# A change to a kernel

A Trainium2 kernel in raw Bass. Each change is traced through the code before it is run; then its result is given, and at the end why.

## The inputs

From the reference program:

~~~python
kernel_name = 'mk_sandwich_d1_jaxref_r8_2d8a92'
~~~

The reference program's inputs, by name, type and shape:

~~~text
L0_attn_x: float32 [2, 1024, 128]
L0_attn_w_in: float32 [384, 128]
L0_attn_kernel_offsets: float32 [16, 16]
L0_attn_kernel_amplitudes: float32 [16, 16]
L0_attn_kernel_sharpness: float32 [16, 16]
L0_ffn_ln1_w: float32 [128]
L0_ffn_ln1_b: float32 [128]
L0_ffn_w_qkv: float32 [128, 384]
L0_ffn_w_proj: float32 [128, 128]
L0_ffn_ln2_w: float32 [128]
L0_ffn_ln2_b: float32 [128]
L0_ffn_gate_w: float32 [128, 8]
L0_ffn_gate_b: float32 [8]
L0_ffn_w1: float32 [8, 128, 512]
L0_ffn_w2: float32 [8, 512, 128]
~~~

## The kernel

This version passes the check below. Parts that the changes do not touch are left out, as marked.

~~~python
import concourse.bass as bass
from concourse import mybir
from contextlib import ExitStack
import numpy as np
def sandwich_kernel(nc, x, w_in, offsets, amplitudes, sharpness, ln1_w, ln1_b, w_qkv, w_proj,
                    ln2_w, ln2_b, gate_w, gate_b, w1, w2, out):
    fp32, bf16 = mybir.dt.float32, mybir.dt.bfloat16
    ALU, ACT, AX = mybir.AluOpType, mybir.ActivationFunctionType, mybir.AxisListType
    B, L, D = x.shape
    P = 128
    T = B * L
    TT = T // P
    H = offsets.shape[0]
    NK = offsets.shape[1]
    DH = D // H
    SCALE = float(np.float32(1.0) / np.sqrt(np.float32(DH)))
    EPS = 1e-5
    E, _, HID = w1.shape
    HC = HID // P
    U = B * H
    QB = L // P
    N = 512
    G = T // N
    TG = N // P
    LEAST = -3.0e38
    PAIRS = H // 2
    KR = 7 * DH
    QK_DMAS = 10
    SUM_LOADS = 5
    HP = P // 2
    NU = 2 * U
# ... lines 32 to 39 stand in the diff
    BODIES = -(-NS // 4)
    LAST = NS - 4 * (BODIES - 1)
# ... lines 42 to 48 left out
    bias_dram = nc.dram_tensor("bias_rows", (H, 2 * L), fp32, kind="Internal").ap()
    bp_dram = nc.dram_tensor("bias_parts", (H, 3, 2 * L), bf16, kind="Internal").ap()
    with ExitStack() as ctx:
        def sb(name, shape, dt=fp32):
            return ctx.enter_context(nc.sbuf_tensor(name, shape, dt))
        def sem(name):
            return ctx.enter_context(nc.semaphore(name))
# ... lines 56 to 59 left out
        q_rows = sb("q_rows", [P, SLOTS, L], bf16)
        k_rows = sb("k_rows", [P, SLOTS, L], bf16)
        minus = sb("minus", [3, L], bf16)
        halves = sb("halves", [P, TB])
        w_moe = sb("w_moe", [P, E, 2 * HID])
        bias_tab = w_moe[:, :, :].rearrange("p e w -> p (e w)")[:, 0:4 * TAW].rearrange("p (s c) -> p s c", s=4)
# ... lines 66 to 72 stand in the diff
        parts = side[:, 0:3 * L].bitcast(bf16).rearrange("p (s t n) -> p s t n", s=2, t=3)
        rest = side[:, 3 * L:5 * L].rearrange("p (r s n) -> p r s n", r=2, s=2)
        sums = side[:, 5 * L:6 * L]
        dens = side[0:H, 6 * L:7 * L]
# ... lines 77 to 83 left out
        at = [0]
# ... lines 85 to 93 left out
        in_tile = inside(TT * NS).rearrange("p (t j) -> p t j", t=TT)
        has_place = inside(TT * P // 2).bitcast(bf16).rearrange("p (t n) -> p t n", t=TT)
# ... lines 96 to 101 stand in the diff
        w_proj_sb = sb("w_proj_sb", [P, D])
        gate_w_sb = sb("gate_w_sb", [P, E])
# ... lines 104 to 109 left out
        ident_b = sb("ident_b", [P, P], bf16)
        order = sb("order", [P, E])
        stats = sb("stats", [P, TT, 6])
        meanvar = sb("meanvar", [P, TT, 2])
        rstd = sb("rstd", [P, TT])
# ... lines 115 to 122 stand in the diff
        gate = sb("gate", [P, TT, E])
        gate_max = sb("gate_max", [P, TT, 1])
        onehot = sb("onehot", [P, TT + 1, E], bf16)
        before = sb("before", [P, P], bf16)
# ... lines 127 to 144 left out
        place = sb("place", [P, TT, E])
# ... lines 146 to 153 left out
        expert_f = sb("expert_f", [P, NS])
        expert_u = sb("expert_u", [P, NS], mybir.dt.uint32)
# ... lines 156 to 163 stand in the diff
        bias_loaded = sem("bias_loaded")
        w_in_loaded = sem("w_in_loaded")
# ... lines 166 to 175 left out
        pick_ready = sem("pick_ready")
# ... lines 177 to 201 left out
        part_step = sem("part_step")
        parts_stored = sem("parts_stored")
# ... lines 204 to 221 stand in the diff
        mrow_loaded = [sem(f"mrow_loaded{s}") for s in range(2)]
        dens_mm = sem("dens_mm")
# ... lines 224 to 267 left out
        def stage_of(n):
            return n // U
# ... lines 270 to 275 left out
        PIECES = 4
        PT = TB // PIECES
        PW = PT * P
# ... lines 279 to 282 left out
        def beside(n, kb):
            for k, first in enumerate(FIRST):
                w = QB * (n - first) + kb
                if k:
                    if w == 3:
                        return "dens", k - 1
                    i = at_piece(w, 5)
                    if i is not None:
                        return "natural", PIECES * (k - 1) + i
                i = at_piece(w, 45)
                if i is not None:
                    return "turn", PIECES * k + i
                for half in range(2):
                    i = at_piece(w, 53 + STEP * half * PIECES)
                    if i is not None:
                        return "qk", PIECES * (2 * k + half) + i
                i = at_piece(w, 69)
                if i is not None:
                    return "v", PIECES * k + i
            if (n, kb) == (14, 5):
                return "fold", 0
            w = QB * (n - LATE) + kb
            if w == 3:
                return "dens", 2
            i = at_piece(w, 5)
            if i is not None:
                return "natural", 2 * PIECES + i
            for t, start in ((3, 13), (4, 45)):
                i = at_piece(w, start)
                if i is not None:
                    return "turn", PIECES * t + i
            i = at_piece(w, 21)
            if i is not None:
                return "proj", i
            if w == 53:
                return "gate", 0
            return None
        MAX_AT = 2
        b_order = [("max", 0)]
        for n in range(NU):
            for kb in range(QB):
                b_order += [("exp", 2 * (QB * n + kb)), ("exp", 2 * (QB * n + kb) + 1)]
                if kb == MAX_AT and n + 1 < NU:
                    b_order.append(("max", n + 1))
# ... lines 327 to 339 stand in the diff
            i = b_place[what] - 3
            if i < 0:
                return None
            kind, k = b_order[i]
            done = {"exp": exp_done, "max": max_copied, "dens": natural_recip, "natural": natural_done, "turn": turned,
# ... lines 345 to 350 stand in the diff
        def sa_slot(i):
            return SA[i % 2]
        LN_A = (None, 2, 4)
        LN_X = (1, 3, 5)
        LN_LATE, LN_TAIL, LN_OUT = 6, 7, 8
# ... lines 356 to 364 left out
        def table_of(queue, n):
            row = bias_dram[head_of(n):head_of(n) + 1, 0:TAW]
            src = bass.AP(row.tensor, row.offset, [[1, P], [1, TAW]])
# ... lines 368 to 375 stand in the diff
                queue.wait_ge(parts_stored, 16 * 8 * (n // H + 1))
            one = [d[a][h:h + 1, 0, 0, b * L:(b + 1) * L] for d in (qp_dram, kp_dram)]
            last = kp_dram[a][h:h + 1, 2, :, b * L:(b + 1) * L]
            q_lo = qp_dram[a][h:h + 1, :, 0, b * L:(b + 1) * L]
            for f in halves_here:
                for r in range(2):
                    queue.dma_start(q_rows[f * HP + 3 * DH * r:f * HP + 3 * DH * (r + 1), slot, :],
                                    bass.AP(one[0].tensor, one[0].offset, [[T, 3 * DH], [1, L]])).then_inc(rows_loaded[slot], 16)
                queue.dma_start(q_rows[f * HP + 6 * DH:f * HP + KR, slot, :],
                                q_lo.rearrange("o d n -> (o d) n")).then_inc(rows_loaded[slot], 16)
                queue.dma_start(k_rows[f * HP:f * HP + 6 * DH, slot, :],
                                bass.AP(one[1].tensor, one[1].offset, [[T, 2 * DH], [0, 3], [1, L]])).then_inc(rows_loaded[slot], 16)
                queue.dma_start(k_rows[f * HP + 6 * DH:f * HP + KR, slot, :],
                                last.rearrange("o d n -> (o d) n")).then_inc(rows_loaded[slot], 16)
# ... lines 390 to 395 left out
        def _(sp):
# ... lines 397 to 417 left out
            def maxima_of(n):
                slot = n % 2
                sp.wait_ge(max_copied, n + 1)
                sp.dma_start(maxima_dram[slot], max_rows[:, slot, :]).then_inc(mrow_stored, 16)
                sp.wait_ge(mrow_stored, 16 * (n + 1))
                maxima = maxima_dram[slot].rearrange("(p q) c -> p (q c)", p=3)
                for f in range(2):
                    sp.dma_start(q_rows[f * HP + KR:f * HP + KR + 3, n % SLOTS, f * N:(f + 1) * N],
# ... lines 426 to 432 stand in the diff
                for slot in range(2):
                    sp.wait_ge(o_stored[slot], 16 * ((H // 2) * r + (heads + 1 - slot) // 2))
# ... lines 435 to 437 left out
                for c in range(4):
                    sp.dma_start(sums[0:heads * DH, c * W:(c + 1) * W],
                                 bass.AP(unit.tensor, unit.offset + VM * W * c,
                                         [[P * W, heads], [W, DH], [1, W]])).then_inc(sums_loaded, 16)
                sp.dma_start(dens[0:heads], bass.AP(unit.tensor, unit.offset + DH * W,
# ... lines 443 to 449 stand in the diff
                one = o_ring[DH:DH + 1, slot, :]
                sp.dma_start(dens[h:h + 1].rearrange("o (c w) -> o c w", c=4),
                             bass.AP(one.tensor, one.offset, [[VM * one.ap[0][0], 4], [1, W]])).then_inc(sums_loaded, 16)
# ... lines 453 to 462 left out
            for c in range(4):
                sp.dma_start(bias_dram[:, c * N:(c + 1) * N], bias_row[VM * c:VM * c + H, :]).then_inc(bias_stored, 16)
            store_parts(0, 1)
            rows_of(sp, 0, (0,))
            rows_of(sp, 1, (0,))
            sp.wait_ge(bias_split, 4)
            for c in range(4):
# ... lines 470 to 478 stand in the diff
            sp.dma_start(gate_w_sb[:], gate_w).then_inc(weights_loaded, 16)
            sp.dma_start(gate_b_sb[:], bass.AP(gate_b.tensor, gate_b.offset, [[0, P], [1, E]])).then_inc(weights_loaded, 16)
            for n, v in enumerate((ln1_w, ln1_b, ln2_w, ln2_b)):
                sp.dma_start(ln_par[:, n:n + 1], v.rearrange("(d o) -> d o", o=1)).then_inc(weights_loaded, 16)
            for n in range(NU):
                if n + 2 < U:
                    if n:
                        sp.wait_ge(exp_done, 2 * QB * n)
# ... lines 487 to 520 left out
        def _(pool):
            steps = [0]
            def chain(ins):
                steps[0] += 1
                ins.then_inc(pool_step, 1)
                pool.wait_ge(pool_step, steps[0])
# ... lines 527 to 535 left out
            chain(nc.gpsimd.affine_select(out=amp_sel[:], in_=amp_sel[:], compare_op=ALU.is_ge, fill=0.0, base=0,
                                          pattern=[[P, 2], [-NK, VM]], channel_multiplier=1))
            nc.gpsimd.affine_select(out=amp_sel[:], in_=amp_sel[:], compare_op=ALU.is_ge, fill=0.0,
                                    base=NK - 1, pattern=[[-P, 2], [NK, VM]], channel_multiplier=-1).then_inc(mask_ready, 1)
# ... lines 540 to 554 left out
            def normalise_twice(k, b, src, dst):
                ts = tiles(b)
                rstd_of(k, b)
                chain(nc.gpsimd.tensor_scalar(rstd_twice[:, ts], meanvar[:, ts, 1], 1.0 + EPS, EPS * EPS, ALU.mult, ALU.add))
                chain(nc.gpsimd.tensor_tensor(rstd_twice[:, ts], rstd_twice[:, ts], halves[:], ALU.pow))
                apply(k, b, rstd_twice, src, dst)
            rstd_of(0, 0)
# ... lines 562 to 571 stand in the diff
            nc.gpsimd.tensor_tensor(bias_rest, bias_row, bias_parts[:, 0, :], ALU.subtract).then_inc(bias_split, 1)
            pool.wait_ge(bias_split, 2)
            nc.gpsimd.tensor_copy(bias_parts[:, 1, :], bias_rest).then_inc(bias_split, 1)
            pool.wait_ge(bias_split, 3)
# ... lines 576 to 590 stand in the diff
                nc.gpsimd.tensor_tensor(mid, m, hi, ALU.subtract).then_inc(split_step, 1)
# ... lines 592 to 597 stand in the diff
                hi, mid, lo = (parts[:, s, t, cols] for t in range(3))
# ... lines 599 to 621 left out
            chain(nc.gpsimd.affine_select(out=before[:], in_=ones_b[:], compare_op=ALU.is_gt, fill=0.0, base=0,
                                          pattern=[[1, P]], channel_multiplier=-1))
            chain(nc.gpsimd.memset(lower[:], 1.0))
            chain(nc.gpsimd.affine_select(out=lower[:], in_=lower[:], compare_op=ALU.is_gt, fill=0.0, base=0,
                                          pattern=[[1, E], [-1, E]], channel_multiplier=0))
            for dst, pattern, base, per_row in ((tile_start, [[P, NS + 1]], 0, 0), (tile_no, [[1, NS]], 0, 0),
                                                (next_tile_no, [[1, TT]], 1, 0), (row_no, [[0, 1]], 0, 1),
                                                (col_no, [[1, P]], 0, 0), (spare_no, [[P, NS]], P + T, 1)):
                chain(nc.gpsimd.iota(dst[:], pattern, base=base, channel_multiplier=per_row,
                                     allow_small_or_imprecise_dtypes=True))
            pool.sem_inc(moe_consts_ready, 1)
            for n in range(NU):
# ... lines 634 to 639 stand in the diff
                    if k and p == 2:
# ... lines 641 to 680 left out
        def _(act):
# ... lines 682 to 688 left out
            for t in range(2):
                act.wait_ge(bias_sq, t + 1)
                nc.scalar.activation(bias_e[:, t, :], bias_e[:, t, :], ACT.Exp,
                                     scale=neg_sharp[:, t:t + 1]).then_inc(bias_exp, 1)
            for gi in range(2):
# ... lines 694 to 698 left out
                for s in range(2):
                    act.wait_ge(part_rest, 2 * gi + s + 1)
                    nc.scalar.copy(parts[:, s, 1, cols], rest[:, gi, s, :]).then_inc(part_mid, 1)
            for gi in range(2):
                act.wait_ge(first_v, gi + 1)
                nc.scalar.copy(v_nat[:, group(gi), :], bank[:, gi, :].rearrange("p (t d) -> p t d", t=TG)).then_inc(v_copied, 1)
            act.wait_ge(bias_stored, 16 * 4)
            row = bias_dram[0:1, 0:TAW]
            for lo, hi, landed in ((0, L, tab_first), (L, TAW, tab_loaded[0])):
                act.dma_start(bias_tab[:, 0, lo:hi], bass.AP(row.tensor, row.offset + lo, [[1, P], [1, hi - lo]])).then_inc(landed, 16)
                if lo == 0:
                    rows_of(act, 0, (1,))
            rows_of(act, 1, (1,))
# ... lines 712 to 720 stand in the diff
                    act.wait_ge(mrow_stored, 16 * (n - 1))
                nc.scalar.copy(max_rows[:, n % 2, :], src).then_inc(max_copied, 1)
            def turn_out(i):
                t, q = i // PIECES, i % PIECES
                act.wait_ge(turned_mm, i + 1)
                dst, src = feat_b[:, q * PW:(q + 1) * PW], b_bank(("turn", i))[:, 0:PW]
                if t < 3:
                    src = reversed_tiles(src)
                if t in (0, 3):
                    nc.scalar.copy(dst, src).then_inc(turned, 1)
                else:
                    par = 2 if t == 4 else 0
                    act.wait_ge(weights_loaded, 16 * 8)
                    nc.scalar.activation(dst, src, ACT.Identity, scale=ln_par[:, par:par + 1],
                                         bias=ln_par[:, par + 1:par + 2]).then_inc(turned, 1)
            def qk_out(i):
# ... lines 737 to 740 left out
                nc.scalar.activation(rest[:, gi, s, col:col + PW], b_bank(("qk", i))[:, 0:PW], ACT.Copy,
                                     scale=(1.0 if s else SCALE)).then_inc(qk_copied, 1)
            def v_out(i):
# ... lines 744 to 746 left out
                if k:
# ... lines 748 to 771 stand in the diff
                        turn_out(k)
# ... lines 773 to 777 left out
            for gi in range(2):
                act.wait_ge(out_tp, gi + 1)
                nc.scalar.copy(feat[:, (2 + gi) * N:(3 + gi) * N], bank[:, gi, :]).then_inc(out_feat, 1)
# ... lines 781 to 784 left out
            for t in range(TB, TT):
                nc.scalar.activation(norm[:, t, :], y_res[:, t, :], ACT.Identity, scale=rstd[:, t:t + 1],
                                     bias=shift_by[:, t:t + 1]).then_inc(ln_done[LN_TAIL], 1)
# ... lines 788 to 793 left out
            for b in range(B):
                act.wait_ge(ln_shift, b + 2)
                for t in (b * TB + 3, b * TB + 6, b * TB + 7):
                    nc.scalar.activation(norm[:, t, :], y_res[:, t, :], ACT.Identity, scale=rstd[:, t:t + 1],
                                         bias=shift_by[:, t:t + 1]).then_inc(ln_done[LN_OUT + b], 1)
        @block.vector
        def _(dve):
# ... lines 801 to 825 left out
            for gi in range(2):
                dve.wait_ge(first_tp, gi + 1)
                nc.vector.tensor_copy(feat_b[:, gi * N:(gi + 1) * N], reversed_tiles(bank[:, gi, :])).then_inc(first_feat, 1)
            for gi in range(2):
# ... lines 830 to 837 left out
                                            ALU.subtract).then_inc(part_lo, 1)
# ... lines 839 to 864 stand in the diff
            def natural(recips, b, t, count, src):
                dve.wait_ge(natural_mm, count)
                dve.wait_ge(natural_recip, recips)
                many = src.shape[-1] // P
                nc.vector.tensor_tensor(norm[:, b * TB + t:b * TB + t + many, :].rearrange("p t (h d) -> p (t h) d", h=H),
                                        src.rearrange("p (t h d) -> p (t h) d", t=many, h=H),
                                        spread_ap(recip[:, t, :], [1, many * H], [0, DH]), ALU.mult).then_inc(natural_done, 1)
            def add_projection(t, src):
                many = src.shape[-1] // P
                nc.vector.tensor_tensor(y_res[:, t:t + many, :], y_res[:, t:t + many, :],
                                        src.rearrange("p (t d) -> p t d", t=many), ALU.add).then_inc(proj_added, 1)
            gate_b_half = spread_ap(gate_b_sb[:, :], [0, TB], [1, E])
            for m in range(2):
                for qb in range(QB):
# ... lines 879 to 886 stand in the diff
                    if kind == "dens":
                        invert_dens(k, b_bank(("dens", k))[:, 0:TB * H])
# ... lines 889 to 938 left out
            def chain(ins):
                n[0] += 1
                ins.then_inc(gate_step, 1)
                dve.wait_ge(gate_step, n[0])
# ... lines 943 to 1047 left out
        def _(pe):
# ... lines 1049 to 1066 left out
            for gi in range(2):
                cols = slice(gi * N, (gi + 1) * N)
                pe.wait_ge(first_feat, gi + 1)
                nc.tensor.matmul(bank[:, 4 + 2 * gi, :], w_in_t[:, 2, :], reversed_tiles(feat_b[:, cols]), start=True, stop=True).then_inc(first_q, 1)
                nc.tensor.matmul(bank[:, 5 + 2 * gi, :], w_in_t[:, 0, :], feat_b[:, cols], start=True, stop=True).then_inc(first_k, 1)
            pe.wait_ge(amp_ready, 2)
            pe.wait_ge(bias_exp, 2)
            for t in range(2):
                for c in range(4):
                    ins = nc.tensor.matmul(bank[VM * c:VM * (c + 1), 3, :], amp_sel[:, t, :],
                                           bias_e[:, t, c * N:(c + 1) * N],
                                           start=(t == 0), stop=(t == 1), tile_position=(0, VM * c))
            ins.then_inc(bias_mm, 1)
            for gi in range(2):
# ... lines 1081 to 1100 stand in the diff
                for c in range(4):
                    ins = nc.tensor.matmul(AV[VM * c:VM * (c + 1), :], v_ring[:, n % 4, kb, :],
                                           prob[:, kb, c * W:(c + 1) * W], start=(kb == 0), stop=(kb == QB - 1),
# ... lines 1104 to 1109 stand in the diff
            def b_bank_free(what):
                free = b_free(what)
                if free:
# ... lines 1113 to 1131 stand in the diff
                ins.then_inc(dens_mm, 1)
            def turn_sums(first, many, dst):
                for tt in range(many):
                    ins = nc.tensor.transpose(dst[:, tt * P:(tt + 1) * P], sums[:, (first + tt) * P:(first + tt + 1) * P], ident[:])
                ins.then_inc(natural_mm, 1)
            def beside_block(kind, i):
                b_bank_free((kind, i))
                dst, q = b_bank((kind, i)), i % PIECES
                if kind == "dens":
                    pe.wait_ge(sums_loaded, 16 * SUM_LOADS * (i + 1))
                    turn_dens(dst)
                if kind == "natural":
                    turn_sums(q * PT, PT, dst)
                if kind == "turn":
                    t = i // PIECES
                    b = (1, 0, 1, 0, 0)[t]
                    if t == 3:
                        pe.wait_ge(natural_done, 2 * PIECES + q + 1)
                    else:
                        pe.wait_ge(ln_done[LN_X[t] if t < 3 else LN_LATE], (q + 1) * PT)
                    turn(norm, b * TB + q * PT, dst, PT).then_inc(turned_mm, 1)
                if kind == "qk":
                    k, c, s = i // (2 * PIECES), (i // 2) % PIECES, i % 2
                    weight = (w_in_t[:, 2, :], w_in_t[:, 0, :])[s] if k == 0 else w_qkv_sb[:, s, :]
                    pe.wait_ge(turned, PIECES * k + c + 1)
                    piece = feat_b[:, c * PW:(c + 1) * PW]
                    nc.tensor.matmul(dst[:, 0:PW], weight, piece if s else reversed_tiles(piece), start=True, stop=True).then_inc(qk_mm, 1)
                if kind == "v":
                    times(feat_b, q * PT, w_in_t[:, 1, :] if i < PIECES else w_qkv_sb[:, 2, :], dst, D, PT).then_inc(v_mm, 1)
                if kind == "proj":
                    pe.wait_ge(turned, 3 * PIECES + q + 1)
                    times(feat_b, q * PT, w_proj_sb[:], dst, D, PT).then_inc(proj_mm, 1)
                if kind == "fold":
                    pe.wait_ge(fold_ready, 5)
                    nc.tensor.matmul(dst[:, 0:2 * E], ones_f[:], gate_fold[:].rearrange("p a e -> p (a e)"), start=True, stop=True).then_inc(fold_mm, 1)
                if kind == "gate":
                    pe.wait_ge(turned, 5 * PIECES)
                    times(feat_b, 0, gate_w_sb[:], dst, E, TB).then_inc(gate_mm, 1)
# ... lines 1170 to 1175 left out
            rows_ready(1)
            for qb in range(QB):
                block_a(1, qb)
# ... lines 1179 to 1220 stand in the diff
                    what = beside(n, kb)
                    if what:
                        beside_block(what[0], what[1])
            pe.wait_ge(exp_done, 2 * QB * NU)
# ... lines 1225 to 1288 left out
def kernel(**inputs):
# ... lines 1290 to 1295 left out
    for name in _INS:
        a = _np.ascontiguousarray(inputs[name])
        arrays[f"in_{name}_dram"] = a
        args.append(nc.dram_tensor(f"in_{name}_dram", a.shape, _mybir.dt.from_np(a.dtype), kind="ExternalInput").ap())
    shape = inputs['L0_attn_x'].shape
    args.append(nc.dram_tensor("out_dram", shape, _mybir.dt.float32, kind="ExternalOutput").ap())
# ... lines 1302 to 1304 left out
~~~

## The check

Each version is built for the chip and then run in the instruction-level simulator with its race detector on. The run must end, and the outputs must be finite and agree with the reference within bounds. A version can fail by a data race, a semaphore race, a deadlock, NaN or inf, wrong values, a read of memory that it has not written, or a refusal by the build. The simulator fills memory that was never written with NaN and refuses most reads of bytes that still belong to an earlier tile.

## Change 1, to the kernel above

~~~diff
--- before.py
+++ after.py
@@ -32,8 +32,10 @@
     LEAD = 4
     SLOTS = 8
     TAW = 2 * L - P
-    SKW = 2 * L - 32
     VM = 32
+    SHIFTS = 16
+    SR = 3 * SHIFTS
+    SKW = L - P + VM * 3 + SHIFTS + L // 2
     W = L // 4
     TB = TT // B
     NS = (T - E) // P + E
@@ -66,7 +68,7 @@
         skew_mem = sb("skew_mem", [P, 3 * L])
         skew = skew_mem[:, :].bitcast(bf16).rearrange("p (s c) -> p s c", s=3)
         feat = skew_mem[:, 0:T]
-        no_use = sb("no_use", [P, 2, L], bf16)
+        no_use = sb("no_use", [P, 4, N], bf16)
         prob_mem = sb("prob_mem", [P, 2 * QB * L])
         prob = prob_mem[:, 0:QB * L].rearrange("p (k q) -> p k q", k=QB)
         side = prob_mem[:, QB * L:2 * QB * L]
@@ -96,6 +98,7 @@
         assert at[0] <= 13 * L
         v_ring = sb("v_ring", [P, 4, QB, VM])
         o_ring = sb("o_ring", [P, 2, W])
+        o_halves = sb("o_halves", [P, 2, 2, W])
         w_in_nat = sb("w_in_nat", [P, 3, D])
         w_in_t = sb("w_in_t", [P, 3, D])
         w_qkv_sb = sb("w_qkv_sb", [P, 3, D])
@@ -115,8 +118,8 @@
         shift_by = sb("shift_by", [P, TT])
         recip = sb("recip", [P, TB, H])
         rstd_twice = sb("rstd_twice", [P, TT])
-        pick = sb("pick", [96, 32], bf16)
-        unit_max = sb("unit_max", [P, 2, QB])
+        pick = sb("pick", [HP + SR, 2, VM], bf16)
+        unit_max = sb("unit_max", [P, 2, 2, QB])
         max_rest = sb("max_rest", [P, 2, QB])
         max_parts = sb("max_parts", [P, 2, 3 * QB], bf16)
         max_rows = sb("max_rows", [3 * QB, 2, P], bf16)
@@ -156,8 +159,9 @@
         token_u = sb("token_u", [P, NS], mybir.dt.uint32)
         bank = ctx.enter_context(nc.psum_tensor("bank", [P, 8, N], fp32))
         SA = [bank[:, 0:2, :], bank[:, 2:4, :]]
-        SB = [bank[:, 4 + n, :] for n in range(3)]
-        AV = bank[:, 7, 0:W]
+        SA_HALF = [bank[:, n, :] for n in range(3)]
+        SB = [bank[:, 5 + n, :] for n in range(3)]
+        AV_UPPER, AV = bank[:, 3, 0:W], bank[:, 4, 0:W]
         def spread_ap(ap, *dims):
             return bass.AP(ap.tensor, ap.offset, [list(ap.ap[0])] + [list(d) for d in dims])
         x_loaded = [sem(f"x_loaded{g}") for g in range(G)]
@@ -204,18 +208,20 @@
         rows_loaded = [sem(f"rows_loaded{s}") for s in range(SLOTS)]
         skew_loaded = [sem(f"skew_loaded{s}") for s in range(3)]
         tab_loaded = [sem(f"tab_loaded{s}") for s in range(4)]
-        sa_done = sem("sa_done")
+        sa_done = [sem(f"sa_done{f}") for f in range(2)]
         max_done = sem("max_done")
-        sb_done = sem("sb_done")
-        raw_done = sem("raw_done")
-        bias_added = sem("bias_added")
+        max_joined = sem("max_joined")
+        sb_done = [sem(f"sb_done{f}") for f in range(2)]
         exp_done = sem("exp_done")
         v_ready = sem("v_ready")
         av_done = sem("av_done")
-        o_ready = sem("o_ready")
+        av_upper_done = sem("av_upper_done")
+        o_copied = sem("o_copied")
+        o_summed = sem("o_summed")
         o_stored = [sem(f"o_stored{s}") for s in range(2)]
         sums_loaded = sem("sums_loaded")
         split_step = sem("split_step")
+        max_t_lower = sem("max_t_lower")
         max_t_mm = sem("max_t_mm")
         max_copied = sem("max_copied")
         mrow_stored = sem("mrow_stored")
@@ -327,13 +333,16 @@
                 if beside(n, kb):
                     b_order.append(beside(n, kb))
         b_place = {what: i for i, what in enumerate(b_order)}
-        def by_dve(n, kb, f):
-            return stage_of(n) == 0 and f == 1 and kb in (1, 4, 7)
-        dve_before = [0]
-        for n in range(NU):
-            for kb in range(QB):
-                for f in range(2):
-                    dve_before.append(dve_before[-1] + by_dve(n, kb, f))
+        def halved(m):
+            return 2 <= m < U + 2
+        def half_no(m, qb, f):
+            return 2 * (QB * (m - 2) + qb) + (1 - f)
+        def maxima_until(m, qb, f=0):
+            if m < 2:
+                return QB * m + qb + 1
+            if halved(m):
+                return 2 * QB + half_no(m, qb, f) + 1
+            return 2 * QB + 2 * QB * U + QB * (m - U - 2) + qb + 1
         def b_bank(what):
             return SB[b_place[what] % 3]
         def b_free(what):
@@ -345,6 +354,8 @@
                     "qk": qk_copied, "v": v_copied, "proj": proj_added, "gate": gate_added, "fold": fold_done}[kind]
             return done, k + 1 + (2 if kind == "v" else 0)
         def max_t(n):
+            if 1 <= n <= U:
+                return b_bank(("max", n))[0:3 * QB, 0:P]
             return b_bank(("max", n))[0:3 * QB, 0:P // 2].bitcast(bf16)
         def exp_no(n, kb, f):
             return 2 * (QB * n + kb) + f
@@ -368,8 +379,9 @@
             queue.dma_start(bias_tab[:, n % 4, :], src).then_inc(tab_loaded[n % 4], 16)
         def skew_of(queue, n):
             row = bp_dram[head_of(n):head_of(n) + 1, 0, 0:SKW]
-            src = bass.AP(row.tensor, row.offset, [[1, 32], [2 * L, 3], [1, SKW]])
-            queue.dma_start(skew[0:96, n % 3, 0:SKW], src).then_inc(skew_loaded[n % 3], 16)
+            for f in range(2):
+                src = bass.AP(row.tensor, row.offset + f * N, [[1, SHIFTS], [2 * L, 3], [1, SKW]])
+                queue.dma_start(skew[f * HP:f * HP + SR, n % 3, f * N:f * N + SKW], src).then_inc(skew_loaded[n % 3], 16)
         def rows_of(queue, n, halves_here=(0, 1)):
             a, b, h, slot = stage_of(n), batch_of(n), head_of(n), n % SLOTS
             if n % H == 0:
@@ -426,7 +438,10 @@
                                  maxima[:, f * N:(f + 1) * N]).then_inc(mrow_loaded[slot], 16)
             def store_sums(n):
                 slot = n % 2
-                sp.wait_ge(o_ready, n + 1)
+                if stage_of(n) == 0:
+                    sp.wait_ge(o_summed, n + 1)
+                else:
+                    sp.wait_ge(o_copied, n + 1)
                 sp.dma_start(o_dram[n % U], o_ring[:, slot, :]).then_inc(o_stored[slot], 16)
             def load_sums(r, heads=H):
                 b = r % B
@@ -443,7 +458,7 @@
                                                     [[P * W, heads], [VM * W, 4], [1, W]])).then_inc(sums_loaded, 16)
             def last_sums(n):
                 slot, h = n % 2, head_of(n)
-                sp.wait_ge(o_ready, n + 1)
+                sp.wait_ge(o_copied, n + 1)
                 for c in range(4):
                     sp.dma_start(sums[h * DH:(h + 1) * DH, c * W:(c + 1) * W],
                                  o_ring[VM * c:VM * c + DH, slot, :]).then_inc(sums_loaded, 16)
@@ -470,9 +485,9 @@
                 sp.dma_start(bp_dram[:, :, c * N:(c + 1) * N], bias_parts[VM * c:VM * c + H]).then_inc(bias_parts_stored, 16)
             sp.wait_ge(bias_parts_stored, 16 * 4)
             skew_of(sp, 0)
+            rows_of(sp, 2)
             maxima_of(0)
             skew_of(sp, 1)
-            rows_of(sp, 2)
             rows_of(sp, 3)
             sp.dma_start(w_qkv_sb[:], w_qkv.rearrange("d (c n) -> d c n", c=3)).then_inc(weights_loaded, 16)
             sp.dma_start(w_proj_sb[:], w_proj).then_inc(weights_loaded, 16)
@@ -562,10 +577,12 @@
             chain(nc.gpsimd.memset(v_ring[:], 0.0))
             nc.gpsimd.memset(v_ring[:, :, :, DH:DH + 1], 1.0).then_inc(ones_ready, 1)
             chain(nc.gpsimd.memset(pick[:], 0.0))
-            for n in range(3):
-                chain(nc.gpsimd.affine_select(out=pick[:], in_=pick[:], compare_op=ALU.not_equal, fill=1.0,
-                                              base=-n, pattern=[[-3, 32]], channel_multiplier=1))
-            pool.sem_inc(pick_ready, 1)
+            first_shifts = pick[:, 0, 0:SHIFTS]
+            for f in range(2):
+                for n in range(3):
+                    chain(nc.gpsimd.affine_select(out=first_shifts, in_=first_shifts, compare_op=ALU.not_equal, fill=1.0,
+                                                  base=-n - f * HP, pattern=[[-3, SHIFTS]], channel_multiplier=1))
+            nc.gpsimd.tensor_copy(pick[:, 1, SHIFTS:2 * SHIFTS], first_shifts).then_inc(pick_ready, 1)
             pool.wait_ge(bias_out, 1)
             nc.gpsimd.tensor_copy(bias_parts[:, 0, :], bias_row).then_inc(bias_split, 1)
             pool.wait_ge(bias_split, 1)
@@ -576,15 +593,18 @@
             nc.gpsimd.tensor_tensor(bias_parts[:, 2, :], bias_rest, bias_parts[:, 1, :], ALU.subtract).then_inc(bias_split, 1)
             def v_of(n):
                 if n >= 4:
-                    pool.wait_ge(av_done, n - 3)
+                    pool.wait_ge(o_copied, n - 3)
                 if n % H == 0:
                     pool.wait_ge(v_copied, 2 + PIECES * (n // H))
                 h, b = head_of(n), batch_of(n)
                 nc.gpsimd.tensor_copy(v_ring[:, n % 4, :, 0:DH], v_nat[:, tiles(b), h * DH:(h + 1) * DH]).then_inc(v_ready, 1)
             def split_maxima(n):
                 slot = n % 2
-                pool.wait_ge(max_done, QB * (n + 1))
-                m, r = unit_max[:, slot, :], max_rest[:, slot]
+                if halved(n):
+                    pool.wait_ge(max_joined, n - 1)
+                else:
+                    pool.wait_ge(max_done, maxima_until(n, QB - 1))
+                m, r = unit_max[:, slot, 0, :], max_rest[:, slot]
                 hi, mid, lo = (max_parts[:, slot, k * QB:(k + 1) * QB] for k in range(3))
                 nc.gpsimd.tensor_copy(hi, m).then_inc(split_step, 1)
                 pool.wait_ge(split_step, 4 * n + 1)
@@ -592,6 +612,11 @@
                 nc.gpsimd.tensor_tensor(r, m, hi, ALU.subtract).then_inc(split_step, 1)
                 pool.wait_ge(split_step, 4 * n + 3)
                 nc.gpsimd.tensor_tensor(lo, r, mid, ALU.subtract).then_inc(split_step, 1)
+            def add_sums(n):
+                pool.wait_ge(o_copied, n + 1)
+                if n >= 2:
+                    pool.wait_ge(o_stored[n % 2], 16 * (n // 2))
+                nc.gpsimd.tensor_tensor(o_ring[:, n % 2, :], o_halves[:, n % 2, 0, :], o_halves[:, n % 2, 1, :], ALU.add).then_inc(o_summed, 1)
             def split_parts(k, gi, s):
                 cols = slice(gi * N, (gi + 1) * N)
                 full = rest[:, gi, s, :]
@@ -634,6 +659,8 @@
                 if n + 1 < NU:
                     split_maxima(n + 1)
                     v_of(n + 1)
+                if 1 <= n <= U:
+                    add_sums(n - 1)
                 for k, first in enumerate(FIRST):
                     p = n - first
                     b = (1, 0, 1)[k]
@@ -712,9 +739,15 @@
             table_of(act, 1)
             def evacuate(n):
                 act.wait_ge(av_done, n + 1)
-                if n >= 2:
-                    act.wait_ge(o_stored[n % 2], 16 * (n // 2))
-                nc.scalar.copy(o_ring[:, n % 2, :], AV).then_inc(o_ready, 1)
+                if stage_of(n) == 0:
+                    act.wait_ge(av_upper_done, n + 1)
+                    if n >= 2:
+                        act.wait_ge(o_summed, n - 1)
+                    nc.scalar.copy(o_halves[:, n % 2, :, :], bank[:, 3:5, 0:W]).then_inc(o_copied, 1)
+                else:
+                    if n >= 2:
+                        act.wait_ge(o_stored[n % 2], 16 * (n // 2))
+                    nc.scalar.copy(o_ring[:, n % 2, :], AV).then_inc(o_copied, 1)
             def maxima_out(n, src):
                 act.wait_ge(max_t_mm, n + 1)
                 if n >= 2:
@@ -748,24 +781,28 @@
                     act.wait_ge(v_ready, H * k)
                 nc.scalar.copy(v_nat[:, t:t + PT, :], b_bank(("v", i))[:, 0:PW].rearrange("p (t d) -> p t d", t=PT)).then_inc(v_copied, 1)
             maxima_out(0, max_t(0))
-            act.wait_ge(max_done, QB)
+            act.wait_ge(max_done, maxima_until(0, QB - 1))
             table_of(act, 2)
+            def exponential(n, kb, f):
+                act.wait_ge(sb_done[f], QB * n + kb + 1)
+                nc.scalar.activation(prob[:, kb, f * N:(f + 1) * N], b_bank(("exp", exp_no(n, kb, f))), ACT.Exp).then_inc(exp_done, 1)
             for n in range(NU):
+                if n == U:
+                    evacuate(n - 1)
                 for kb in range(QB):
-                    if kb == 2 and n:
+                    if kb == 2 and n > U:
                         evacuate(n - 1)
-                    for half in range(2):
-                        i = exp_no(n, kb, half)
-                        if by_dve(n, kb, half):
-                            act.wait_ge(bias_added, dve_before[i + 1])
-                        else:
-                            act.wait_ge(sb_done, i + 1 - dve_before[i + 1])
-                        nc.scalar.activation(prob[:, kb, half * N:(half + 1) * N],
-                                             b_bank(("exp", exp_no(n, kb, half))), ACT.Exp).then_inc(exp_done, 1)
+                    exponential(n, kb, 0)
+                    if stage_of(n) == 0:
+                        if kb == 1 and n:
+                            evacuate(n - 1)
+                        if kb == MAX_AT + 1:
+                            maxima_out(n + 1, max_t(n + 1))
+                    exponential(n, kb, 1)
                     if kb == 0 and n + 3 < U:
-                        act.wait_ge(max_done, QB * (n + 2))
+                        act.wait_ge(max_done, maxima_until(n + 1, QB - 1))
                         table_of(act, n + 3)
-                    if kb == MAX_AT and n + 1 < NU:
+                    if kb == MAX_AT and stage_of(n) == 1 and n + 1 < NU:
                         maxima_out(n + 1, max_t(n + 1))
                     kind, k = beside(n, kb) or (None, 0)
                     if kind == "turn":
@@ -839,26 +876,42 @@
                 if gi == 0:
                     dve.wait_ge(bias_mm, 1)
                     nc.vector.tensor_copy(bias_row, bank[:, 3, :]).then_inc(bias_out, 1)
-            def block_max(m, qb):
-                dve.wait_ge(sa_done, QB * m + qb + 1)
-                scores = sa_slot(QB * m + qb).rearrange("p a n -> p (a n)")
+            def bias_of(m, at, many):
+                tab = bias_tab[:, m % 4, at:at + 1]
+                return bass.AP(tab.tensor, tab.offset, [list(tab.ap[0]), [-P, many], [1, P]])
+            def row_max(m, qb, f, scores):
+                keep = unit_max[:, m % 2, f, qb:qb + 1]
+                if stage_of(m) == 0:
+                    many = scores.shape[-1] // P
+                    place = half_no(m, qb, f) % 4 if halved(m) else 2 * (qb % 2)
+                    nc.vector.tensor_tensor_reduce(out=no_use[:, place:place + many // 4, :].rearrange("p a (k c) -> p (a k) c", c=P),
+                                                   in0=scores.rearrange("p (k c) -> p k c", k=many),
+                                                   in1=bias_of(m, qb * P + L - P - f * N, many), scale=1.0, scalar=LEAST, op0=ALU.add,
+                                                   op1=ALU.max, accum_out=keep).then_inc(max_done, 1)
+                else:
+                    nc.vector.tensor_reduce(keep, scores, AX.X, ALU.max).then_inc(max_done, 1)
+            def tab_ready(m, qb):
                 if stage_of(m) == 0:
                     if m == 0 and qb == 0:
                         dve.wait_ge(tab_first, 16)
                     elif qb == 0 or (m, qb) == (0, 1):
                         dve.wait_ge(tab_loaded[m % 4], 16 * (m // 4 + 1))
-                    tab = bias_tab[:, m % 4, qb * P + L - P:qb * P + L - P + 1]
-                    bias = bass.AP(tab.tensor, tab.offset, [list(tab.ap[0]), [-P, QB], [1, P]])
-                    nc.vector.tensor_tensor_reduce(out=no_use[:, qb % 2, :].rearrange("p (k c) -> p k c", k=QB),
-                                                   in0=scores.rearrange("p (k c) -> p k c", k=QB), in1=bias, scale=1.0, scalar=LEAST, op0=ALU.add,
-                                                   op1=ALU.max, accum_out=unit_max[:, m % 2, qb:qb + 1]).then_inc(max_done, 1)
+            def block_max(m, qb):
+                if halved(m):
+                    for f in (1, 0):
+                        dve.wait_ge(sa_done[f], QB * m + qb + 1)
+                        if f:
+                            tab_ready(m, qb)
+                        row_max(m, qb, f, SA_HALF[half_no(m, qb, f) % 3])
+                    if qb == QB - 1:
+                        dve.wait_ge(max_done, maxima_until(m, qb))
+                        nc.vector.tensor_tensor(unit_max[:, m % 2, 0, :], unit_max[:, m % 2, 0, :], unit_max[:, m % 2, 1, :],
+                                                ALU.max).then_inc(max_joined, 1)
                 else:
-                    nc.vector.tensor_reduce(unit_max[:, m % 2, qb:qb + 1], scores, AX.X, ALU.max).then_inc(max_done, 1)
-            def add_bias(n, kb):
-                half = b_bank(("exp", exp_no(n, kb, 1)))
-                at = N + L - P - kb * P
-                dve.wait_ge(raw_done, dve_before[exp_no(n, kb, 1) + 1])
-                nc.vector.tensor_tensor(half, half, bias_tab[:, n % 4, at:at + N], ALU.add).then_inc(bias_added, 1)
+                    for f in range(2):
+                        dve.wait_ge(sa_done[f], QB * m + qb + 1)
+                    tab_ready(m, qb)
+                    row_max(m, qb, 0, sa_slot(QB * m + qb).rearrange("p a n -> p (a n)"))
             def invert_dens(r, src, lo=0, hi=TB):
                 dve.wait_ge(dens_mm, r + 1)
                 nc.vector.reciprocal(recip[:, lo:hi], src.rearrange("p (t h) -> p t h", h=H)).then_inc(natural_recip, 1)
@@ -879,8 +932,6 @@
                     block_max(m, qb)
             for n in range(NU):
                 for kb in range(QB):
-                    if by_dve(n, kb, 1):
-                        add_bias(n, kb)
                     if n + 2 < NU:
                         block_max(n + 2, kb)
                     kind, k = beside(n, kb) or (None, 0)
@@ -1081,20 +1132,33 @@
                 times(feat_b, gi * TG, w_in_t[:, 1, :], bank[:, gi, :], D).then_inc(first_v, 1)
             def scores_a(m, qb, f):
                 rows = slice(f * HP, f * HP + KR)
+                return nc.tensor.matmul(sa_slot(QB * m + qb)[:, f, :], q_rows[rows, m % SLOTS, qb * P:(qb + 1) * P],
+                                        k_rows[rows, m % SLOTS, f * N:(f + 1) * N], start=True, stop=True).then_inc(sa_done[f], 1)
+            def sa_free(m, qb):
+                if m < 2:
+                    if QB * m + qb >= 2:
+                        pe.wait_ge(max_done, QB * m + qb - 1)
+                elif m == U + 2 and qb < 2:
+                    pe.wait_ge(max_done, maxima_until(U + 1, QB - 1))
+                else:
+                    pe.wait_ge(max_done, maxima_until(m, qb) - 2)
+            def block_a(m, qb):
+                sa_free(m, qb)
+                for f in range(2):
+                    scores_a(m, qb, f)
+            def half_a(m, qb, f):
+                i = half_no(m, qb, f)
+                if i < 3:
+                    pe.wait_ge(max_done, 2 * QB - 1 + (i == 2))
+                else:
+                    pe.wait_ge(max_done, 2 * QB + i - 2)
+                rows = slice(f * HP, f * HP + KR)
                 for c in range(4):
                     at = qb * P + VM * c
-                    ins = nc.tensor.matmul(sa_slot(QB * m + qb)[VM * c:VM * (c + 1), f, :], q_rows[rows, m % SLOTS, at:at + VM],
+                    ins = nc.tensor.matmul(SA_HALF[i % 3][VM * c:VM * (c + 1), :], q_rows[rows, m % SLOTS, at:at + VM],
                                            k_rows[rows, m % SLOTS, f * N:(f + 1) * N], start=True, stop=True,
                                            tile_position=(f * HP, VM * c))
-                return ins
-            def sa_free(i):
-                if i >= 2:
-                    pe.wait_ge(max_done, i - 1)
-            def block_a(m, qb):
-                sa_free(QB * m + qb)
-                for f in range(2):
-                    ins = scores_a(m, qb, f)
-                ins.then_inc(sa_done, 1)
+                ins.then_inc(sa_done[f], 1)
             def rows_ready(m):
                 pe.wait_ge(rows_loaded[m % SLOTS], 16 * QK_DMAS * (m // SLOTS + 1))
             def weigh_v(n, kb):
@@ -1104,6 +1168,19 @@
                                            tile_position=(0, VM * c))
                 if kb == QB - 1:
                     ins.then_inc(av_done, 1)
+            def weigh_half(n, kb, g):
+                rows = slice(g * HP, (g + 1) * HP)
+                dst = AV_UPPER if g else AV
+                for c in range(4):
+                    ins = nc.tensor.matmul(dst[VM * c:VM * (c + 1), :], v_ring[rows, n % 4, kb, :],
+                                           prob[rows, kb, c * W:(c + 1) * W], start=(kb == 0), stop=(kb == QB - 1),
+                                           tile_position=(g * HP, VM * c))
+                if kb == QB - 1:
+                    ins.then_inc(av_upper_done if g else av_done, 1)
+            def maxima_half(n, g):
+                rows = slice(g * HP, (g + 1) * HP)
+                return nc.tensor.matmul(max_t(n)[:, rows], max_parts[rows, n % 2, :], ident_b[rows, rows], start=True, stop=True,
+                                        tile_position=(g * HP, 0))
             def maxima_t(n, dst):
                 pe.wait_ge(split_step, 4 * n + 4)
                 nc.tensor.transpose(dst, max_parts[:, n % 2, :], ident_b[:]).then_inc(max_t_mm, 1)
@@ -1113,19 +1190,24 @@
                     pe.wait_ge(free[0], free[1])
             def scores_b(n, kb, f):
                 rows = slice(f * HP, f * HP + KR + 3)
+                nc.tensor.matmul(b_bank(("exp", exp_no(n, kb, f))), k_rows[rows, n % SLOTS, kb * P:(kb + 1) * P],
+                                 q_rows[rows, n % SLOTS, f * N:(f + 1) * N], start=True, stop=True).then_inc(sb_done[f], 1)
+            def half_b(n, kb, f):
+                b_bank_free(("exp", exp_no(n, kb, f)))
+                rows = slice(f * HP, f * HP + KR + 3)
                 for c in range(4):
                     at = kb * P + VM * c
-                    ins = nc.tensor.matmul(b_bank(("exp", exp_no(n, kb, f)))[VM * c:VM * (c + 1), :], k_rows[rows, n % SLOTS, at:at + VM],
-                                           q_rows[rows, n % SLOTS, f * N:(f + 1) * N],
-                                           start=True, stop=(stage_of(n) == 1 or by_dve(n, kb, f)),
-                                           tile_position=(f * HP, VM * c))
-                return ins
-            def bias_b(n, kb, f):
+                    nc.tensor.matmul(b_bank(("exp", exp_no(n, kb, f)))[VM * c:VM * (c + 1), :], k_rows[rows, n % SLOTS, at:at + VM],
+                                     q_rows[rows, n % SLOTS, f * N:(f + 1) * N], start=True, stop=False,
+                                     tile_position=(f * HP, VM * c))
+            def bias_b(n, kb, f, part):
+                rows = slice(f * HP, f * HP + SR)
                 for c in range(4):
-                    at = f * N - kb * P + 32 * c + L - P
-                    ins = nc.tensor.matmul(b_bank(("exp", exp_no(n, kb, f)))[32 * c:32 * (c + 1), :], pick[:], skew[0:96, n % 3, at:at + N],
-                                           start=False, stop=True, tile_position=(0, 32 * c))
-                ins.then_inc(sb_done, 1)
+                    at = f * N - kb * P + VM * c + L - P + SHIFTS * part
+                    ins = nc.tensor.matmul(b_bank(("exp", exp_no(n, kb, f)))[VM * c:VM * (c + 1), :], pick[rows, part, :],
+                                           skew[rows, n % 3, at:at + N], start=False, stop=(part == 1), tile_position=(f * HP, VM * c))
+                if part == 1:
+                    ins.then_inc(sb_done[f], 1)
             def turn_dens(dst):
                 for t in range(TB):
                     ins = nc.tensor.transpose(dst[:, t * H:(t + 1) * H], dens[:, t * P:(t + 1) * P], ident[0:H, 0:H])
@@ -1179,42 +1261,78 @@
                 if qb == 1:
                     maxima_t(0, max_t(0))
             pe.wait_ge(pick_ready, 1)
-            for n in range(NU):
+            def value_of(n, kb):
+                return (n, kb - 2) if kb >= 2 else (n - 1, kb + 6)
+            def value_ready(n, kb):
+                if n >= 0:
+                    pe.wait_ge(exp_done, 2 * (QB * n + kb) + 2)
+                    if kb == 0:
+                        pe.wait_ge(v_ready, n + 1)
+                        if n:
+                            pe.wait_ge(o_copied, n)
+            for n in range(U):
                 m = n + 2
                 pe.wait_ge(mrow_loaded[n % 2], 32 * (n // 2 + 1))
-                if stage_of(n) == 0:
-                    pe.wait_ge(skew_loaded[n % 3], 16 * (n // 3 + 1))
+                pe.wait_ge(skew_loaded[n % 3], 32 * (n // 3 + 1))
+                rows_ready(m)
+                for kb in range(QB):
+                    value = value_of(n, kb)
+                    half_b(n, kb, 0)
+                    half_a(m, kb, 1)
+                    if kb == MAX_AT + 1:
+                        pe.wait_ge(max_t_lower, n + 1)
+                        maxima_half(n + 1, 1).then_inc(max_t_mm, 1)
+                    bias_b(n, kb, 0, 0)
+                    if value[1] == 0:
+                        half_b(n, kb, 1)
+                        bias_b(n, kb, 0, 1)
+                        bias_b(n, kb, 1, 0)
+                        half_a(m, kb, 0)
+                        bias_b(n, kb, 1, 1)
+                        value_ready(value[0], value[1])
+                        weigh_half(value[0], value[1], 0)
+                        weigh_half(value[0], value[1], 1)
+                    else:
+                        value_ready(value[0], value[1])
+                        if value[0] >= 0:
+                            weigh_half(value[0], value[1], 1)
+                        bias_b(n, kb, 0, 1)
+                        half_a(m, kb, 0)
+                        half_b(n, kb, 1)
+                        bias_b(n, kb, 1, 0)
+                        if value[0] >= 0:
+                            weigh_half(value[0], value[1], 0)
+                        bias_b(n, kb, 1, 1)
+                    if kb == MAX_AT:
+                        b_bank_free(("max", n + 1))
+                        pe.wait_ge(split_step, 4 * (n + 1) + 4)
+                        maxima_half(n + 1, 0).then_inc(max_t_lower, 1)
+                    what = beside(n, kb)
+                    if what:
+                        beside_block(what[0], what[1])
+            for kb in (6, 7):
+                value_ready(U - 1, kb)
+                for g in range(2):
+                    weigh_half(U - 1, kb, g)
+            for n in range(U, NU):
+                m = n + 2
+                pe.wait_ge(mrow_loaded[n % 2], 32 * (n // 2 + 1))
                 if m < NU:
                     rows_ready(m)
                 for kb in range(QB):
+                    value = value_of(n, kb)
                     for f in range(2):
                         b_bank_free(("exp", exp_no(n, kb, f)))
-                        ins = scores_b(n, kb, f)
-                        if stage_of(n) == 1:
-                            ins.then_inc(sb_done, 1)
-                        if by_dve(n, kb, f):
-                            ins.then_inc(raw_done, 1)
+                        scores_b(n, kb, f)
                         if m < NU:
                             if f == 0:
-                                sa_free(QB * m + kb)
-                            ins = scores_a(m, kb, 1 - f)
-                    if m < NU:
-                        ins.then_inc(sa_done, 1)
-                    if stage_of(n) == 0:
-                        for f in range(2):
-                            if not by_dve(n, kb, f):
-                                bias_b(n, kb, f)
-                    if kb < 2:
-                        if n:
-                            pe.wait_ge(exp_done, 2 * (QB * (n - 1) + kb + 6) + 2)
-                            weigh_v(n - 1, kb + 6)
-                    else:
-                        if kb == 2:
-                            pe.wait_ge(v_ready, n + 1)
-                            if n:
-                                pe.wait_ge(o_ready, n)
-                        pe.wait_ge(exp_done, 2 * (QB * n + kb - 2) + 2)
-                        weigh_v(n, kb - 2)
+                                sa_free(m, kb)
+                                if (n, kb) == (U, 1):
+                                    pe.wait_ge(o_copied, U)
+                            scores_a(m, kb, 1 - f)
+                    if value[0] >= U:
+                        value_ready(value[0], value[1])
+                        weigh_v(value[0], value[1])
                     if kb == MAX_AT and n + 1 < NU:
                         b_bank_free(("max", n + 1))
                         maxima_t(n + 1, max_t(n + 1))
~~~

### Trace

1. Hunks in order.
 - Constants: `SHIFTS`=16, `SR`=48, new `SKW`.
 - Buffers: `no_use` reshaped, `o_halves` added, `pick` [112,2,32], `unit_max` gets a half axis.
 - PSUM: `SA_HALF` banks 0–2, `AV_UPPER` 3, `AV` 4, `SB` 5–7.
 - Semaphores: `sa_done` and `sb_done` per half; `max_joined`, `av_upper_done`, `o_copied`, `o_summed`, `max_t_lower` new; `raw_done`, `bias_added`, `o_ready` gone.
 - Helpers `halved`, `half_no`, `maxima_until`; `max_t` is fp32 for units 1..U.
 - SP: two skew DMAs per unit, `store_sums` waits changed, `rows_of(sp, 2)` earlier.
 - Pool: `pick` construction, `split_maxima` wait, `add_sums`.
 - ACT: `evacuate`, order of the exponentials.
 - DVE: half maxima and the join; `add_bias` removed.
 - PE: half scores, two-part bias, half value products, a separate stage-1 loop.

2. Sizes. The printed relations fit L=1024, N=512, QB=8, D=128, DH=8, KR=56, H=16, U=32, NU=64. SKW = 1024-128+96+16+512 = 1520. The skew destination ends at 512+1520 = 2032 of 2048 columns. The last source element is 512+15+1519 = 2046 of 2048.

3. Does `bias_b` read unwritten skew? For f=0, kb=7, c=0, part 0, `at` = -896+0+896 = 0. For kb=0, c=3, part 1, it is 896+96+16 = 1008, ending at 1520. For f=1 both ends shift by 512, giving 512..2032, which is what that half's DMA writes. Partitions are 0–47 and 64–111, the ones `rows` names.

4. Is `pick` right? The select puts 1 where p = 3·col + n + 64f, n=0..2. Shift s therefore sums partitions 3s..3s+2, the three bias parts. The copy places the same picture at columns 16–31 of part 1, and `at` gains 16 there, so row 16+s reads offset `at`+16+s. The memset clears the rest, and `chain` waits between the Pool steps. The copy itself carries `pick_ready`.

5. Skew reuse: both DMAs raise one semaphore, and PE waits for `32 * (n // 3 + 1)`, the complete pair. The printed SP wait `exp_done, 2 * QB * n` stands before that unit's loads; the exact calls after it are left out. Exponentials follow the bias matmuls, so that wait covers the old reads.

6. Half score slots. `half_no(2,0,1)`=0, then 1, 2. Indices 0 and 1 use banks 0 and 1 and wait for max_done 15, which ends block 14. Index 2 uses bank 2 and waits 16, ending block 15. Index 3 waits 17, meaning half 0 is read. In the middle, index i waits 16+i-2, so halves through i-3 are done. Two row tiles alternate in a bank, which the Trainium skill's PSUM page forbids at the same time; the max_done wait closes that.

7. DVE order is f=1 then f=0, agreeing with `half_no`. Each `sa_done[f]` receives one increment per block from `scores_a` or `half_a`. `no_use` place i%4 was last written by half i-4; the PE wait for half i already required halves through i-3. On entry, places 0 and 1 follow max_done 15, while 2 and 3 follow 16. The old scratch is not overwritten unordered.

8. Bias for a half maximum starts at `qb*P + L-P - f*N`. For qb=0, f=1 this is 384, and three backward steps end at 0. Table reuse waits for `maxima_until(n + 1, QB - 1)`, well after unit n-1's maxima; the removed `add_bias` was the later reader, so no reader is left exposed.

9. The join at qb=7 first waits for both half results through max_done. `max_joined` is 1 for unit 2, and Pool waits n-1=1. The last halved unit is 33, waiting 32. Units 0, 1 and those from 34 write half 0 only, which is what Pool reads. Overwriting needs PE to enter the next use's unit after `mrow_loaded`, hence after the split.

10. Maximum transpose. Two row tiles write one bank, columns 0–63 and 64–127. Could they overlap? The first increments `max_t_lower`, and `pe.wait_ge(max_t_lower, n + 1)` precedes the second. The second start clears bits, not data, and its columns are disjoint. ACT waits for `max_t_mm`, raised by the second.

11. Could delayed `maxima_out` deadlock the three SB banks? With a beside block at kb=2, positions are max p, beside p+1, exp(3,0) p+2, exp(3,1) p+3. Only exp(3,1) waits for the maximum copy. PE issues the upper maximum and finishes bias for exp(3,0) before `half_b(n,3,1)`. ACT does exp(3,0), copies the maximum, then exp(3,1). No cycle.

12. Value products: at (0,2) value is (0,0). Bank 3 was last SA slot 1; max_done 16 was awaited at half index 2, at kb=1. Bank 4 held an initial projection, and the row loads descend from the splits that read it. Lower products use bank 4, upper ones bank 3, so no bank sees two row tiles at once.

13. Evacuation. At (n,1) ACT waits both `av` semaphores after exponential half 0. PE issues `half_b(n,1,1)` before the final lower product, and its bank depends only on unit n's kb=0 work, already done. PE starts the next accumulation at kb=2 after `o_copied` n. `o_halves` reuse waits for `o_summed` n-1, the sum two units before. Pool splits n+1 and makes v n+1 before waiting for o_copied n, so those consumers are not held behind it.

14. Summed stores: `add_sums` waits for the o_ring slot's previous store; `store_sums` waits for the new sum. At n=U Pool still adds unit U-1. Stage 1 evacuation waits for that slot's store as well. The v ring waits for o_copied n-3, which covers both halves.

15. Stage boundary: PE drains (U-1,6) and (U-1,7), ACT evacuates first at n=U. SA banks 0–1 wait for all halves; at (U,1), `pe.wait_ge(o_copied, U)` protects bank 3 before `scores_a`. The later count `maxima_until(m, qb) - 2` releases block qb-2. Values with value[0] below U are skipped, being already consumed.

16. Legality: K=59 or 48 from partition 64 lies in the second row half, and output quadrants match `VM*c`. Full-width `scores_a` and `scores_b` use one bank per half. Pool adds only SBUF tensors. Added space is about 4.3 KiB per partition; the total cannot be formed from the printed declarations. The tail's bank use is left out.

17. The riskiest new access is the bank 3 handover between SA, AV_UPPER and SA again. Max_done 16 closes the entry and o_copied U the exit. No printed line yields a fault, so passing is the forecast, with the remaining doubt in the unseen tail and space total.

Verdict before the run: it passes the check (chance of passing: 79 in 100).

### Result

The version passed the check. It also gave the right result on a Trainium2 chip.

## Why change 1 passed

A near version failed with a data race:

~~~text
RaceCondition: Single-core race (core 0)
WRITE(no_use) without proper synchronization with prior op WRITE(no_use) which is DVE instruction #70, but this WRITE is only synchronized with DVE instructions through #69.
[cut]
~~~

From that version to this one:

~~~diff
--- before.py
+++ after.py
@@ -69,5 +69,5 @@
         skew = skew_mem[:, :].bitcast(bf16).rearrange("p (s c) -> p s c", s=3)
         feat = skew_mem[:, 0:T]
-        no_use = sb("no_use", [P, 2, L], bf16)
+        no_use = sb("no_use", [P, 4, N], bf16)
         prob_mem = sb("prob_mem", [P, 2 * QB * L])
         prob = prob_mem[:, 0:QB * L].rearrange("p (k q) -> p k q", k=QB)
@@ -161,7 +161,6 @@
         SA = [bank[:, 0:2, :], bank[:, 2:4, :]]
         SA_HALF = [bank[:, n, :] for n in range(3)]
-        SB = [bank[:, 4 + n, :] for n in range(3)]
-        AV = bank[:, 7, 0:W]
-        AV_UPPER = bank[:, 3, 0:W]
+        SB = [bank[:, 5 + n, :] for n in range(3)]
+        AV_UPPER, AV = bank[:, 3, 0:W], bank[:, 4, 0:W]
         def spread_ap(ap, *dims):
             return bass.AP(ap.tensor, ap.offset, [list(ap.ap[0])] + [list(d) for d in dims])
@@ -745,6 +744,5 @@
                     if n >= 2:
                         act.wait_ge(o_summed, n - 1)
-                    both = bass.AP(AV.tensor, AV.offset, [list(AV.ap[0]), [AV_UPPER.offset - AV.offset, 2], [1, W]])
-                    nc.scalar.copy(o_halves[:, n % 2, :, :], both).then_inc(o_copied, 1)
+                    nc.scalar.copy(o_halves[:, n % 2, :, :], bank[:, 3:5, 0:W]).then_inc(o_copied, 1)
                 else:
                     if n >= 2:
@@ -886,5 +884,6 @@
                 if stage_of(m) == 0:
                     many = scores.shape[-1] // P
-                    nc.vector.tensor_tensor_reduce(out=no_use[:, 1 - f if halved(m) else qb % 2, 0:many * P].rearrange("p (k c) -> p k c", k=many),
+                    place = half_no(m, qb, f) % 4 if halved(m) else 2 * (qb % 2)
+                    nc.vector.tensor_tensor_reduce(out=no_use[:, place:place + many // 4, :].rearrange("p a (k c) -> p (a k) c", c=P),
                                                    in0=scores.rearrange("p (k c) -> p k c", k=many),
                                                    in1=bias_of(m, qb * P + L - P - f * N, many), scale=1.0, scalar=LEAST, op0=ALU.add,
~~~

The easiest place to break was the scratch output `no_use`. Nothing reads it, but the checker's rule, which the message states, is that a later DVE write over it must be synchronised with the earlier one.

DVE learns of its own finished maxima through PE: `half_a` waits `max_done`, then raises `sa_done[f]`. Half i≥3 waits `2 * QB + i - 2`, so only halves through i-3 are covered.

The near version used row `1 - f`, so half i reused half i-2's row, which is too recent. Entry was short too: half 1 took row 1, last written by block 15 (qb=7), while `2 * QB - 1` = 15 covers only block 14. The message's #70, with synchronisation only through #69, fits a gap of one instruction; the pair is likely block 15 and half 1, as it is not named.

Here `place = half_no(m, qb, f) % 4` on `[P, 4, N]` makes the earlier writer half i-4. At entry, halves 0 and 1 overwrite block 14's places 0–1 after 15. Halves 2 and 3 overwrite block 15's places 2–3 after 16 and 17. The original two full rows were safe because block i waited `i - 1`, covering block i-2.

The trace in hindsight. Step 7 decided it, with step 6's counts: it tested reuse at distance four and both entry places. Step 17 nevertheless ranked the bank 3 handover as riskiest; the near run points to `no_use`.

Step 16 is false in "about 4.3 KiB": `o_halves` adds 4096 bytes, `unit_max` 64, `pick` 64 and `no_use` none, so 4224 bytes, or 4.125 KiB per partition.

Step 2 inferred the sizes from printed relations. Step 5 rested partly on left-out SP lines, and step 12's bank 4 entry on partly left-out chains. The pass settles the space total and, for the checker, the tail's bank use; the separate chip run gave the right result.

To carry over. When a change splits one block into halves and their output rotates over scratch places, compare the reuse distance with how far the producer's semaphore wait reaches back, at steady state and at the first halves, even for scratch that is never read.
